# A change to a kernel

A Trainium2 kernel in raw Bass. Each change is traced through the code before it is run; then its result is given, and at the end why.

## The inputs

From the reference program:

~~~python
kernel_name = 'mk_seq_postln_d1_jaxref_r4_1a4246'
~~~

The reference program's inputs, by name, type and shape:

~~~text
L0_attn_hidden_states: float32 [16, 512, 256]
L0_attn_Wq: float32 [256, 256]
L0_attn_Wk: float32 [256, 256]
L0_attn_Wv: float32 [256, 256]
L0_attn_Wb: float32 [4, 256]
L0_attn_qconv_w: float32 [256, 4]
L0_attn_kconv_w: float32 [256, 4]
L0_attn_vconv_w: float32 [256, 4]
L0_attn_fir_short_w: float32 [4, 64, 3]
L0_attn_fir_long_w: float32 [4, 64, 63]
L0_attn_gate_w1: float32 [512, 288]
L0_attn_gate_b1: float32 [512]
L0_attn_gate_w2: float32 [16, 512]
L0_attn_log_temp: float32 [4]
L0_attn_base_bias: float32 [4, 4]
L0_attn_floor_raw: float32 [4, 4]
L0_attn_onorm_w: float32 [64]
L0_attn_Wo: float32 [256, 256]
L0_ffn_router_w: float32 [256, 8]
L0_ffn_router_b: float32 [8]
L0_ffn_we_gate: float32 [8, 256, 256]
L0_ffn_we_up: float32 [8, 256, 256]
L0_ffn_we_down: float32 [8, 256, 256]
~~~

## The kernel

This version passes the check below. Parts that the changes do not touch are left out, as marked.

~~~python
from contextlib import ExitStack
import concourse.bass as bass
from concourse import mybir
F32 = mybir.dt.float32
F32R = mybir.dt.float32r
BF16 = mybir.dt.bfloat16
U32 = mybir.dt.uint32
I32 = mybir.dt.int32
ALU = mybir.AluOpType
ACT = mybir.ActivationFunctionType
AX = mybir.AxisListType
P = 128
BATCH, SEQ, D = 16, 512, 256
HEADS, DH = 4, 64
TOKENS = BATCH * SEQ
TILES = TOKENS // P
TPB = SEQ // P
CH = D // P
# ... lines 19 to 26 left out
def need(eng, sem, value):
    if isinstance(value, int) and value <= 0:
        return
    eng.wait_ge(sem, value)
def hold(eng, sem, value):
    need(eng, sem, value)
    if not isinstance(value, int):
# ... lines 34 to 41 left out
def conv_and_fir(nc, t):
    G = BATCH * CH
    HALF = P // 2
    TB, RV, NF, XB, LAG = 8, 4, 3, 4, 4
    QUAD = OCT // 2
    OCTETS = D // OCT
    with ExitStack() as ctx:
        def sb(name, shape, dt=F32):
            return ctx.enter_context(nc.sbuf_tensor("A_" + name, shape, dt))
# ... lines 51 to 53 left out
        def sem(name):
            sems.append(nc.alloc_semaphore(name="A_" + name))
            return sems[-1]
# ... lines 57 to 65 left out
        work = sb("work", [P, XB * CH * SEQ + 2 * SEQ + 3 * (HALF + SEQ) + 3 * SEQ])
# ... lines 67 to 69 left out
        place = [0]
        def part(n):
            place[0] += n
            return work[:, place[0] - n:place[0]]
        x_t = part(XB * CH * SEQ).rearrange("p (u c n) -> p u c n", u=XB, c=CH)
# ... lines 75 to 83 left out
        x_in = [sem(f"x_in{i}") for i in range(XB)]
# ... lines 85 to 104 left out
        def turned_range(n):
            s, m = n // CH, n % CH
            return slice(m * P, (m + 1) * P), slice(s * TPB, (s + 1) * TPB)
        with nc.Block() as block:
            @block.sync
            def _(sp):
# ... lines 111 to 114 left out
                for s in range(BATCH + LAG):
                    if s < BATCH:
                        need(sp, projected, CH * (s - XB + 1))
                        sp.dma_start(x_t[:, s % XB], xd[:, :, s * SEQ:(s + 1) * SEQ]).then_inc(x_in[s % XB], 16)
                    q = s - LAG
                    if q >= 0:
                        rows = slice(q * TPB, (q + 1) * TPB)
# ... lines 122 to 168 left out
            def _(pe):
                pe.wait_ge(weights_in, 48)
                pe.wait_ge(pool_ok, 3)
                def project(n):
                    s, m = n // CH, n % CH
                    pe.wait_ge(x_in[s % XB], 16 * (s // XB + 1))
                    need(pe, taps, 3 * (n - 1))
                    for c in range(CH):
                        mm = nc.tensor.matmul(ps_x[n % 2][:], wv[:, c, m * P:(m + 1) * P],
                                              x_t[:, s % XB, c, :], start=c == 0, stop=c == CH - 1)
# ... lines 179 to 320 left out
NEXP, TOPK = 8, 2
# ... lines 322 to 330 left out
ROW = D + 8
TOK2, SECOND, LEAN = D, D + 1, D + 2
# ... lines 333 to 339 left out
def delta_and_gate(nc, t, keep):
    with ExitStack() as ctx:
        def sb(name, shape, dt=F32):
            return ctx.enter_context(nc.sbuf_tensor("B_" + name, shape, dt))
        def ps(name, shape=(P, 512)):
            return ctx.enter_context(nc.psum_tensor("B_ps_" + name, list(shape), F32))
        def sem(name):
            return ctx.enter_context(nc.semaphore("B_" + name))
# ... lines 348 to 355 left out
        before = sb("before", [P, P], BF16); ones = sb("ones", [P, P], BF16)
# ... lines 357 to 380 left out
        rl = sb("rl", [P, PT, NEXP]); mx8 = sb("mx8", [P, PT, 8]); mi8 = sb("mi8", [P, PT, 8], U32)
# ... lines 382 to 396 left out
        sl_in = [sem(f"short_long_in{i}") for i in range(2)]; x_in = [sem(f"x_in{i}") for i in range(2)]
# ... lines 398 to 431 left out
        def hp(h):
            return slice((h % 2) * DH, (h % 2 + 1) * DH)
        with nc.Block() as block:
            @block.sync
            def _(sp):
# ... lines 437 to 463 left out
                def load_x1(i):
                    hold(sp, scattered, 16 * PT * TOPK * i)
                    hold(sp, x1_out, 32 * i)
                    for b in range(2):
                        r = bass.ds(i * PT + b * TPB, TPB)
                        sp.dma_start(x1[:, b, :, 0:D], tok("x")[:, r, :]).then_inc(x_in[b], 16)
# ... lines 470 to 479 left out
                def solve_dmas(p):
                    for k in a_kept:
                        hold(sp, k, 4 * (p + 1))
                    for k in range(NBLK):
                        s = slice(k * BLK, (k + 1) * BLK)
# ... lines 485 to 488 left out
                def solved_dmas(p):
# ... lines 490 to 495 left out
                    for k in (1, 3):
                        s = slice(k * BLK, (k + 1) * BLK)
# ... lines 498 to 508 left out
                def step(i, has_prev, has_next, has_after):
                    load_xg(i, 0)
                    if has_prev:
                        store_x1(i - 1)
                    load_xg(i, 1)
                    if has_next:
                        solve_dmas(i + 1)
                    if has_after:
                        load_xa(i + 2)
                    if has_next:
                        solved_dmas(i + 1)
                    if has_next:
                        load_v(i + 1)
                    load_x1(i)
                    if has_next:
                        load_paths(i + 1)
                step(0, False, True, True)
                with sp.Fori(1, PAIRS - 2) as i:
                    step(i, True, True, True)
                step(PAIRS - 2, True, True, False)
                step(PAIRS - 1, True, False, False)
# ... lines 530 to 536 left out
            def _(pool):
# ... lines 538 to 579 left out
                def scatter(i):
                    pool.wait_ge(rt, RT * (i + 1))
                    pool.wait_ge(leaned, i + 1)
                    pool.nop(nofuse=True)
                    dispatch(pool, t, x1, slot_u, scattered)
# ... lines 585 to 590 left out
                def step(i, has_prev, has_next):
                    if has_next:
                        fill_blocks(i + 1)
                    if has_prev:
                        scatter(i - 1)
                    if has_next:
                        mask_at(i + 1)
                step(0, False, True)
                with pool.Fori(1, PAIRS - 1) as i:
                    step(i, True, True)
                step(PAIRS - 1, True, False)
                pool.wait_ge(scattered, 16 * PT * TOPK * (PAIRS - 1))
            @block.tensor
            def _(pe):
# ... lines 605 to 631 left out
                def betas(p):
                    need(pe, beta_ok, 2 * p)
                    need(pe, rn_ok, 2 * p)
                    if not isinstance(p, int) or p > 1:
# ... lines 636 to 648 left out
                def turn_k(p, j):
                    b, m = j // CH, j % CH
                    for q in range(TPB):
                        s = slice((b * TPB + q) * P, (b * TPB + q + 1) * P)
# ... lines 653 to 655 left out
                def a_products(p, jj):
                    for c in range(4):
                        s = slice((2 * jj + c // 2) * P, (2 * jj + c // 2 + 1) * P)
# ... lines 659 to 663 left out
                def at_products(p, jj):
                    for c in range(4):
                        s = slice((2 * jj + c // 2) * P, (2 * jj + c // 2 + 1) * P)
# ... lines 667 to 721 left out
                def merges(i, has_next):
# ... lines 723 to 741 left out
                    for bank, u0 in ((B4, 0), (B5, 16)):
                        for u in range(u0, u0 + 16):
                            for q in range(2):
                                s = slice(q * 64, q * 64 + 32)
# ... lines 746 to 782 left out
                def from_state(i, s):
                    pe.wait_ge(r_s, 6 * i + 2 * s)
                    for c in range(4):
                        b, m = c // 2, c % 2
                        tl = slice((b * TPB + s) * P, (b * TPB + s + 1) * P)
# ... lines 788 to 790 left out
                    for c in range(4):
                        b, m = c // 2, c % 2
                        tl = slice((b * TPB + s) * P, (b * TPB + s + 1) * P)
# ... lines 794 to 919 left out
                def rank(i):
                    pe.wait_ge(rt, RT * i + 7)
                    pe.wait_ge(rn_ok, 2 * min(i + 3, PAIRS) if isinstance(i, int) else 2 * (i + 3))
# ... lines 923 to 943 left out
                def step(i, has_prev, has_next):
                    if has_next:
                        hold(pe, x_out, 16 * (i + 1))
                        project(i + 1, 0)
                    merges(i, has_next)
                    pe.wait_ge(m_dve, 9 * (i + 1))
                    solve_rows(i, 0)
                    pe.wait_ge(m_act, 9 * (i + 1))
                    if has_prev:
                        turn_mix(i - 1)
                    recur(i, has_prev, has_next)
                    if has_next:
                        stage1b(i + 1, i - 1 if has_prev else None)
                    else:
                        router(i - 1)
                        turn_routes(i - 1)
                        rank(i - 1)
                    for b in range(2):
                        gate(i, b, has_prev, has_next)
                    if has_next:
                        at_first(i + 1)
                    for b in range(2):
                        turn_logits(i, b, has_prev, has_next)
                    if has_next:
                        at_rest(i + 1)
                step(0, False, True)
                with pe.Fori(1, PAIRS - 1) as i:
                    step(i, True, True)
                step(PAIRS - 1, True, False)
# ... lines 973 to 982 left out
            def _(act):
# ... lines 984 to 1020 left out
                def keep_routes(i):
                    act.wait_ge(rt_mm, i + 1)
                    act.wait_ge(beta_turned, min(i + 3, PAIRS) if isinstance(i, int) else i + 3)
# ... lines 1024 to 1064 left out
                def merge(i, k):
# ... lines 1066 to 1070 left out
                    if k == 0:
                        for q in range(2):
                            s = slice(q * 64, q * 64 + 32)
                            cp(z1[s, 16:32, :], c(B3[s, :]))
                    elif k == 1:
                        for q in range(2):
                            s = slice(q * 64, q * 64 + 32)
# ... lines 1078 to 1121 left out
                def lean(i):
                    act.wait_ge(rt, RT * i + 5)
                    A(x1[:].rearrange("p b t c -> p (b t) c")[:, :, LEAN], lead[:], ACT.Tanh, scale=0.5).then_inc(leaned, 1)
                def gate(i, b, has_prev):
# ... lines 1126 to 1130 left out
                    for c in range(HID_CH):
                        act.wait_ge(gate_mm, 4 * half + c + 1)
                        A(hid[:, c, :], X[c % 2][:], ACT.Gelu, bias=b1[:, c:c + 1]).then_inc(gelu_ok, 1)
                        if has_prev and b == 0 and c == 1:
                            lean(i - 1)
# ... lines 1136 to 1146 left out
                def load_solved(p):
                    hold(act, x_out, 16 * (p + 1))
                    for k in (0, 2, 1):
                        s = slice(k * BLK, (k + 1) * BLK)
# ... lines 1151 to 1153 left out
                    for k in (0, 2):
                        s = slice(k * BLK, (k + 1) * BLK)
# ... lines 1156 to 1210 left out
                def step(i, has_prev, has_next, has_after):
                    recur(i, has_prev, has_next)
                    if has_next:
                        stage1b(i + 1, i - 1 if has_prev else None)
                    else:
                        keep_routes(i - 1)
                    for b in range(2):
                        gate(i, b, has_prev)
                    if has_next:
                        keep_at(i + 1)
                    merge_and_mix(i, has_next, has_after)
                step(0, False, True, True)
                with act.Fori(1, PAIRS - 2) as i:
                    step(i, True, True, True)
                step(PAIRS - 2, True, True, False)
                step(PAIRS - 1, True, False, False)
# ... lines 1227 to 1232 left out
                lean(PAIRS - 1)
            @block.vector
            def _(dve):
# ... lines 1236 to 1251 left out
                low = slice(2 * STATS, 3 * STATS)
# ... lines 1253 to 1277 left out
                def stage1b(p, last=None, first=False):
# ... lines 1279 to 1291 left out
                    def keep_even(jj):
                        ts = slice(2 * jj, 2 * jj + 2)
# ... lines 1294 to 1311 left out
                    if last is not None:
                        place(last)
# ... lines 1314 to 1329 left out
                def merge(i, k):
# ... lines 1331 to 1335 left out
                    if k == 0:
                        for q in range(2):
                            s = slice(q * 64, q * 64 + 32)
                            cp(z1[s, 0:16, :], c(B2[s, :]))
                    elif k == 1:
                        for q in range(2):
                            s = slice(q * 64, q * 64 + 32)
# ... lines 1343 to 1360 left out
                def recur(i, has_prev, has_next):
# ... lines 1362 to 1373 left out
                    def state(s):
# ... lines 1375 to 1377 left out
                        for q in range(2):
                            hs = slice(q * DH, (q + 1) * DH)
# ... lines 1380 to 1555 left out
                def add_out(i, b):
                    dve.wait_ge(x_in[b], 16 * (i + 1))
# ... lines 1558 to 1607 left out
                def place(i):
                    c = RT * i
                    o4 = oh[:].rearrange("p (t k) e -> p t k e", k=TOPK)
                    dve.wait_ge(ranked, i + 1)
                    V.tensor_tensor(rk[:], SM[:, 2 * P:2 * P + PT * NEXP].rearrange("p (t e) -> p t e", e=NEXP),
                                    base8[:].unsqueeze(1).to_broadcast([P, PT, NEXP]), ALU.add).then_inc(rt, 1)
                    dve.wait_ge(rt, c + 8)
                    V.tensor_tensor(o4, o4, rk[:].unsqueeze(2).to_broadcast([P, PT, TOPK, NEXP]), ALU.mult).then_inc(rt, 1)
                    dve.wait_ge(rt, c + 9)
                    V.tensor_reduce(slot_f[:], oh[:], AX.X, ALU.add).then_inc(rt, 1)
                    dve.wait_ge(rt, c + 10)
                    dve.nop(nofuse=True)
                    V.tensor_copy(slot_u[:], slot_f[:]).then_inc(rt, 1)
                    V.tensor_reduce(m_sum[:], m_bf[:].rearrange("p t e -> p e t"), AX.X, ALU.add).then_inc(rt, 1)
                    dve.wait_ge(rt, c + 12)
                    V.tensor_tensor(m_acc[:], m_acc[:], m_sum[:], ALU.add).then_inc(rt, 1)
                for g in range(5):
                    taps_of(0, g)
                stage1b(0, first=True)
                solver(0)
                taps_of(1, 0)
                first_rows(0)
                for k in range(5):
                    merge(0, k)
                def step(i, has_prev, has_next, has_after):
                    recur(i, has_prev, has_next)
                    if has_next:
                        stage1b(i + 1, i - 1 if has_prev else None)
                        solver(i + 1)
                    else:
                        choose(i - 1)
                        stats(i)
                        place(i - 1)
                    merge_and_mix(i, has_next, has_after)
                step(0, False, True, True)
                with dve.Fori(1, PAIRS - 2) as i:
                    step(i, True, True, True)
                step(PAIRS - 2, True, True, False)
                step(PAIRS - 1, True, False, False)
                end = PAIRS - 1
                for b in range(2):
                    add_out(end, b)
                    row_stats(end, b)
                scale_norm(end)
                choose(end)
                place(end)
EXTRA = NEXP
NMOE = TOKENS * TOPK // P + EXTRA
SPARE = NEXP * CAP
GU = 2 * D
def experts_and_combine(nc, t, keep):
    with ExitStack() as ctx:
        def sb(name, shape, dt=F32):
            return ctx.enter_context(nc.sbuf_tensor("C_" + name, shape, dt))
        def ps(name):
            return ctx.enter_context(nc.psum_tensor("C_ps_" + name, [P, 512], F32))
        def sem(name):
            return ctx.enter_context(nc.semaphore("C_" + name))
        m_acc = keep["m_acc"]
        def parts(name, shape):
            return [sb(f"{name}_{x}", shape, F32R) for x in ("high", "low")]
        wide, narrow = NEXP * CH * GU, NEXP * CH * D
        w_parts = parts("w", [P, wide + narrow])
        wgu = [w[:, 0:wide].rearrange("p (e c n) -> p e c n", e=NEXP, c=CH) for w in w_parts]
        wd = [w[:, wide:].rearrange("p (e c n) -> p e c n", e=NEXP, c=CH) for w in w_parts]
        PRODUCTS = ((0, 0), (0, 1), (1, 0))
        WP = 6
        ident = sb("ident", [P, P]); ones = sb("ones", [P, P], BF16); zero = sb("zero", [P, NEXP + EXTRA, ROW]); inowhere = sb("inowhere", [P, NEXP + EXTRA], I32)
        i8 = sb("i8", [P, NEXP], I32); it = sb("it", [P, NMOE], I32); i64 = sb("i64", [P, TILES], I32)
        ip = sb("ip", [P, 1], I32)
        f8 = sb("f8", [P, NEXP]); ft = sb("ft", [P, NMOE]); f64 = sb("f64", [P, TILES]); fp = sb("fp", [P, 1])
        cnt = sb("cnt", [P, NEXP]); gt = sb("gt", [P, NEXP, TILES]); tiles = sb("tiles", [P, NEXP])
        below = sb("below", [P, NEXP, NEXP]); tbase = sb("tbase", [P, NEXP]); tend = sb("tend", [P, NEXP])
# ... lines 1681 to 1689 stand in the diff
        YB = 10
        FRONT = 12
        spent = [w[:].bitcast(F32) for w in w_parts]
        per_part = (wide + narrow) // (G4 * TOPK * D)
        def gx(g):
            if g < FRONT:
                flat = keep["area"][:, g * G4 * D:(g + 1) * G4 * D]
            else:
                at = (YB - per_part) * G4 * TOPK * D + (g - FRONT) * G4 * D
                flat = spent[1][:, at:at + G4 * D]
            return flat.rearrange("p (t c) -> p t c", t=G4)
        def gy(g):
            part, at = divmod(g % YB, per_part)
            return spent[part][:, at * G4 * TOPK * D:(at + 1) * G4 * TOPK * D].rearrange("p (t c) -> p t c", t=G4)
        lbn = sb("lbn", [P, 2, G4, 6]); mv = sb("mv", [P, 2, G4, 2]); rstd = sb("rstd", [P, 2, G4]); shift = sb("shift", [P, 2, G4])
        eps = sb("eps", [P, 1])
        ps_x = [ps(f"x{i}") for i in range(2)]; ps_g = [ps(f"g{i}") for i in range(2)]
        ps_a = [ps(f"a{i}") for i in range(2)]; ps_y = [ps(f"y{i}") for i in range(2)]
        w_in, pool_c, idx, counted = keep["experts_in"], sem("pool_const"), sem("tables"), sem("counted")
        tiles_ok, pads_ok, dest_ok = sem("tiles_ok"), sem("pads_ok"), sem("dest_ok")
        zero_ok, normed, rest = sem("zero_ok"), sem("normed"), sem("last_rows")
        zeroed, spare_ok = sem("pads_zeroed"), sem("spare_zeroed")
        x_in = [sem(f"x_in{i}") for i in range(XB)]; w_high, w_low, x_low, a_low = sem("w_high"), sem("w_low"), sem("x_low"), sem("a_low")
        y_out = [sem(f"y_out{i}") for i in range(2)]
        x_turned, x_kept, gu_mm, silu_ok, act_ok = (sem(n) for n in ("x_turned", "x_kept", "gu_mm", "silu_ok", "act_ok"))
        a_turned, a_kept, y_mm, y_kept = (sem(n) for n in ("a_turned", "a_kept", "y_mm", "y_kept"))
        gy_in = [sem(f"gy_in{i}") for i in range(YB)]; front_in, gx_in = sem("front_in"), [sem(f"gx_in{i}") for i in range(groups - FRONT)]
        fin, rooted, scaled = sem("final_dve"), sem("final_rooted"), sem("final_scaled")
        out_ok = sem("out")
        FIN = 2 + 2 * G4
        PL = 4
        xs = t["xs_d"]
        ytok = t["y_d"][0:TOPK * TOKENS].rearrange("(t p k) c -> p t (k c)", p=P, k=TOPK)
        tok = lambda n: t[n].rearrange("(t p) c -> p t c", p=P)
        with nc.Block() as block:
            @block.sync
            def _(sp):
                sp.wait_ge(zero_ok, 4)
                for k in range(EXTRA):
                    sp.dma_start(xs[SPARE + k * P:SPARE + (k + 1) * P, :], zero[:, NEXP + k]).then_inc(spare_ok, 16)
                sp.wait_ge(pads_ok, 1)
                for e in range(NEXP):
                    row = sp.value_load(pad_i[0:1, e:e + 1], min_val=0, max_val=NEXP * CAP - P)
                    sp.dma_start(xs[bass.ds(row, P), :], zero[:, e]).then_inc(zeroed, 16)
                sp.wait_ge(rest, 16 * PT * TOPK)
                sp.wait_ge(tiles_ok, 2)
                sp.wait_ge(zeroed, 16 * NEXP)
                sp.wait_ge(spare_ok, 16 * EXTRA)
                def load(j, q):
                    hold(sp, x_turned, j - XB + 1)
                    hold(sp, placed, PL // 2 * (j - XB) + PL - q % 2 * PL // 2)
                    row = sp.value_load(xrow_i[0:1, bass.ds(j, 1)], min_val=0, max_val=SPARE + (EXTRA - 1) * P)
                    sp.dma_start(xb[:, q], xs[bass.ds(row, P), :]).then_inc(x_in[q], 16)
                for q in range(XB):
                    load(q, q)
                with sp.Fori(1, NMOE // XB) as i:
                    for q in range(XB):
                        load(XB * i + q, q)
                def load_y(g):
                    if g >= YB:
                        sp.wait_ge(fin, FIN * (g - YB) + 2)
                    sp.dma_start(gy(g), ytok[:, g * G4:(g + 1) * G4, :]).then_inc(gy_in[g % YB], 16)
                for u in range(2):
                    sp.wait_ge(y_out[u], 16 * NMOE // 2)
                for g in range(YB):
                    load_y(g)
                for g in range(FRONT, groups):
                    sp.dma_start(gx(g), tok("x1_d")[:, g * G4:(g + 1) * G4, :]).then_inc(gx_in[g - FRONT], 16)
                for g in range(YB, groups):
                    load_y(g)
            @block.gpsimd
            def _(pool):
                pool.iota(i8[:], [[1, NEXP]], base=0, channel_multiplier=0).then_inc(pool_c, 1)
                pool.iota(it[:], [[1, NMOE]], base=0, channel_multiplier=0).then_inc(pool_c, 1)
                pool.iota(i64[:], [[P, TILES]], base=0, channel_multiplier=0).then_inc(pool_c, 1)
                pool.iota(ip[:], [[0, 1]], base=0, channel_multiplier=1).then_inc(pool_c, 1)
                pool.iota(inowhere[:], [[P, NEXP + EXTRA]], base=TOPK * TOKENS, channel_multiplier=1).then_inc(pool_c, 1)
                dispatch(pool, t, keep["x1"], keep["slot_u"], rest)
                pool.memset(ident[:], 0.0).then_inc(pool_c, 1)
                pool.wait_ge(pool_c, 6)
                pool.affine_select(out=ident[:], in_=ident[:], compare_op=ALU.not_equal, fill=1.0, base=0,
                                   pattern=[[-1, P]], channel_multiplier=1).then_inc(pool_c, 1)
                def scatter(j, u, q):
                    hold(pool, dest_ok, j + 1)
# ... lines 1774 to 1782 stand in the diff
            def _(pe):
                mm = nc.tensor.matmul
                pe.wait_ge(zero_ok, 1)
                mm(ps_y[0][:, 0:NEXP], ones[:], m_acc[:], start=True, stop=True).then_inc(counted, 1)
                pe.wait_ge(w_low, WP)
                pe.wait_ge(pool_c, 7)
                pe.wait_ge(tiles_ok, 2)
                def turn_x(j, q):
                    u = q % 2
                    pe.wait_ge(x_in[q], 16 // XB * (j - q) + 16)
                    need(pe, x_low, j - 1)
                    for c in range(CH):
                        w = nc.tensor.transpose(ps_x[u][:, c * P:(c + 1) * P], xb[:, q, c * P:(c + 1) * P], ident[:])
                    w.then_inc(x_turned, 1)
                def experts(j):
                    both = pe.value_load(ex_i[0:1, bass.ds(j, 1)], min_val=0, max_val=NEXP * NEXP - 1)
                    return both % NEXP, both // NEXP
                def products(out, left, right, u, e, done):
                    n_ = 0
                    for c in range(CH):
                        for lp, rp in PRODUCTS:
                            w = mm(out, left[lp][:, u, c, :], right[rp][:, bass.ds(e, 1), c, :], start=n_ == 0,
                                   stop=n_ == CH * len(PRODUCTS) - 1)
                            n_ += 1
                    w.then_inc(done, 1)
                def gate_up(j, u, e):
                    pe.wait_ge(x_low, j + 1)
                    need(pe, act_ok, j - 1)
                    products(ps_g[u][:], xt, wgu, u, e, gu_mm)
                def turn_act(j, u):
                    pe.wait_ge(act_ok, j + 1)
                    need(pe, a_low, j - 1)
                    for c in range(CH):
                        w = nc.tensor.transpose(ps_a[u][:, c * P:(c + 1) * P], av[:, u, c * P:(c + 1) * P], ident[:])
                    w.then_inc(a_turned, 1)
                def down(j, u, e):
                    pe.wait_ge(a_low, j + 1)
                    need(pe, y_kept, j - 1)
                    products(ps_y[u][:, 0:D], avt, wd, u, e, y_mm)
                turn_x(0, 0)
                turn_x(1, 1)
                gate_up(0, 0, experts(0)[0])
                def step(j, q):
                    u = q % 2
                    e, e_down = experts(j)
                    if not isinstance(j, int) or j > 2:
                        down(j - 3, 1 - u, e_down)
                    if not isinstance(j, int) or j + 1 < NMOE:
                        turn_x(j + 1, (q + 1) % XB)
                    if not isinstance(j, int) or j > 1:
                        turn_act(j - 2, u)
                    gate_up(j, u, e)
                for j in range(1, 3 + XB):
                    step(j, j % XB)
                with pe.Fori(1, NMOE // XB - 1) as i:
                    for k in range(XB):
                        step(XB * i + 3 + k, (3 + k) % XB)
                for j in range(NMOE - XB + 3, NMOE):
                    step(j, j % XB)
                for j in range(NMOE - 3, NMOE):
                    if j > NMOE - 3:
                        turn_act(j, j % 2)
                    down(j, j % 2, experts(j)[0])
            @block.scalar
            def _(act):
                A = nc.scalar.activation
                act.wait_ge(w_in, 16 * 3 * NEXP)
                for k in range(WP):
                    piece = slice(k * (wide + narrow) // WP, (k + 1) * (wide + narrow) // WP)
                    A(w_parts[0][:, piece], keep["area"][:, piece], ACT.Copy).then_inc(w_high, 1)
                def keep_x(j, u):
                    act.wait_ge(x_turned, j + 1)
                    need(act, gu_mm, j - 1)
                    A(xt[0][:, u].rearrange("p c n -> p (c n)"), ps_x[u][:, 0:D], ACT.Copy).then_inc(x_kept, 1)
                def keep_a(j, u):
                    act.wait_ge(a_turned, j + 1)
                    need(act, y_mm, j - 1)
                    A(avt[0][:, u].rearrange("p c n -> p (c n)"), ps_a[u][:, 0:D], ACT.Copy).then_inc(a_kept, 1)
                def silu(j, u):
                    act.wait_ge(gu_mm, j + 1)
                    need(act, act_ok, j - 1)
                    A(sg[:, u], ps_g[u][:, 0:D], ACT.Silu).then_inc(silu_ok, 1)
                def keep_y(j, u, q):
                    act.wait_ge(y_mm, j + 1)
                    if not isinstance(j, int) or j > 1:
                        act.wait_ge(y_out[u], 8 * (j - u))
                    act.wait_ge(placed, PL // 2 * (j - q % 2) + PL)
                    A(yb[:, u], ps_y[u][:, 0:D], ACT.Copy, scale=share[:, q:q + 1]).then_inc(y_kept, 1)
                def step(j, q):
                    u = q % 2
                    if not isinstance(j, int) or j + 1 < NMOE:
                        keep_x(j + 1, 1 - u)
                    if not isinstance(j, int) or j > 1:
# ... lines 1876 to 1900 stand in the diff
                def norm(g):
                    act.wait_ge(scaled, 2 * (g + 1))
                    for j in range(G4):
                        w = A(gx(g)[:, j], gx(g)[:, j], ACT.Identity, bias=shift[:, g % 2, j:j + 1],
                              scale=rstd[:, g % 2, j:j + 1])
                    w.then_inc(normed, 1)
                def store(g):
                    act.wait_ge(normed, g + 1)
                    act.dma_start(tok("out")[:, g * G4:(g + 1) * G4, :], gx(g)).then_inc(out_ok, 16)
                for g in range(groups):
                    root(g)
                    if g:
                        norm(g - 1)
                        store(g - 1)
                norm(groups - 1)
                store(groups - 1)
                act.wait_ge(out_ok, 16 * groups)
            @block.vector
            def _(dve):
                V = nc.vector
                count = [0]
                def then(ins):
                    ins.then_inc(idx, 1)
                    count[0] += 1
                    dve.wait_ge(idx, count[0])
                V.memset(ones[:], 1.0).then_inc(zero_ok, 1)
                V.memset(zero[:], 0.0).then_inc(zero_ok, 1)
                dve.wait_ge(pool_c, 5)
                bc = lambda x, d, shape: x.unsqueeze(d).to_broadcast(shape)
                V.memset(eps[:], 1e-5).then_inc(idx, 1)
                V.tensor_copy(f8[:], i8[:]).then_inc(idx, 1)
                V.tensor_copy(ft[:], it[:]).then_inc(idx, 1)
                V.tensor_copy(f64[:], i64[:]).then_inc(idx, 1)
                V.tensor_copy(fp[:], ip[:]).then_inc(idx, 1)
                count[0] = 5
                dve.wait_ge(zero_ok, 2)
                V.tensor_copy(zero[:, :, TOK2], inowhere[:]).then_inc(zero_ok, 1)
                V.memset(zero[:, :, SECOND:SECOND + 1], -1.0).then_inc(zero_ok, 1)
                dve.wait_ge(counted, 1)
                then(V.tensor_copy(cnt[:], ps_y[0][:, 0:NEXP]))
                then(V.scalar_tensor_tensor(pad[:], f8[:], float(CAP), cnt[:], ALU.mult, ALU.add))
                V.tensor_copy(pad_i[:], pad[:]).then_inc(pads_ok, 1)
                s = [P, NEXP, TILES]
                then(V.tensor_tensor(gt[:], bc(cnt[:], 2, s), bc(f64[:], 1, s), ALU.is_gt))
                then(V.tensor_reduce(tiles[:], gt[:], AX.X, ALU.add))
                s = [P, NEXP, NEXP]
                then(V.tensor_tensor(below[:], bc(f8[:], 2, s), bc(f8[:], 1, s), ALU.is_gt))
                then(V.tensor_tensor(below[:], below[:], bc(tiles[:], 1, s), ALU.mult))
                then(V.tensor_reduce(tbase[:], below[:], AX.X, ALU.add))
                then(V.tensor_tensor(tend[:], tbase[:], tiles[:], ALU.add))
                s = [P, NMOE, NEXP]
                then(V.tensor_tensor(ge[:], bc(ft[:], 2, s), bc(tend[:], 1, s), ALU.is_ge))
                then(V.tensor_reduce(ex[:], ge[:], AX.X, ALU.add))
                then(V.tensor_scalar(exc[:], ex[:], float(NEXP - 1), None, ALU.min))
                then(V.tensor_copy(exb[:, 0:3], exc[:, 0:3]))
                then(V.scalar_tensor_tensor(exb[:, 3:NMOE], exc[:, 0:NMOE - 3], float(NEXP), exc[:, 3:NMOE], ALU.mult, ALU.add))
                V.tensor_copy(ex_i[:], exb[:]).then_inc(tiles_ok, 1)
                then(V.tensor_tensor(ge[:], ge[:], bc(tiles[:], 1, s), ALU.mult))
                then(V.tensor_reduce(tb[:], ge[:], AX.X, ALU.add))
                then(V.tensor_tensor(tb[:], ft[:], tb[:], ALU.subtract))
                then(V.tensor_scalar(xrow[:], ex[:], float(CAP), None, ALU.mult))
                V.scalar_tensor_tensor(xrow_i[:], tb[:], float(P), xrow[:], ALU.mult, ALU.add).then_inc(tiles_ok, 1)
                def gated(j, u):
                    dve.wait_ge(silu_ok, j + 1)
                    need(dve, a_turned, j - 1)
                    V.tensor_tensor(av[:, u], sg[:, u], ps_g[u][:, D:GU], ALU.mult).then_inc(act_ok, 1)
                def low_x(j, u):
                    dve.wait_ge(x_kept, j + 1)
                    need(dve, gu_mm, j - 1)
                    flat = lambda x: x[:, u].rearrange("p c n -> p (c n)")
                    V.tensor_tensor(flat(xt[1]), ps_x[u][:, 0:D], flat(xt[0]), ALU.subtract).then_inc(x_low, 1)
                def low_a(j, u):
                    dve.wait_ge(a_kept, j + 1)
                    need(dve, y_mm, j - 1)
# ... lines 1975 to 1987 stand in the diff
                    dve.wait_ge(placed, n + 2)
                    V.tensor_tensor(dest[:, two], other[:, two], xb[:, q:q + 2, TOK2], ALU.add).then_inc(dest_ok, 2)
                    V.tensor_tensor(other[:, two], other[:, two], lean, ALU.mult).then_inc(placed, 1)
                    dve.wait_ge(placed, n + 3)
                    V.tensor_tensor(share[:, two], even[:, two], other[:, two], ALU.add).then_inc(placed, 1)
                for k in range(WP):
                    piece = slice(k * (wide + narrow) // WP, (k + 1) * (wide + narrow) // WP)
                    dve.wait_ge(w_high, k + 1)
                    V.tensor_tensor(w_parts[1][:, piece], keep["area"][:, piece], w_parts[0][:, piece],
                                    ALU.subtract).then_inc(w_low, 1)
# ... lines 1998 to 2003 stand in the diff
                    if not isinstance(j, int) or j > 1:
# ... lines 2005 to 2011 stand in the diff
                    for k in range(XB):
# ... lines 2013 to 2019 stand in the diff
                    c, u = FIN * g, g % 2
                    if g < FRONT:
                        dve.wait_ge(front_in, 16 * FRONT)
                    else:
                        dve.wait_ge(gx_in[g - FRONT], 16)
                    dve.wait_ge(gy_in[g % YB], 16 * (g // YB + 1))
                    for k in range(TOPK):
                        if k:
                            dve.wait_ge(fin, c + 1)
                        V.tensor_tensor(gx(g), gx(g), gy(g)[:, :, k * D:(k + 1) * D], ALU.add).then_inc(fin, 1)
                    dve.wait_ge(fin, c + 2)
                    for j in range(G4):
                        V.bn_stats(lbn[:, u, j], gx(g)[:, j]).then_inc(fin, 1)
                    need(dve, normed, g - 1)
                    for j in range(G4):
                        dve.wait_ge(fin, c + 2 + j + 1)
                        V.bn_aggr(mv[:, u, j], lbn[:, u, j]).then_inc(fin, 1)
                def combined(g):
                    u = g % 2
                    dve.wait_ge(rooted, g + 1)
                    V.reciprocal(rstd[:, u], rstd[:, u]).then_inc(scaled, 1)
                    dve.wait_ge(scaled, 2 * g + 1)
                    V.scalar_tensor_tensor(shift[:, u], mv[:, u, :, 0], -1.0, rstd[:, u], ALU.mult, ALU.mult).then_inc(scaled, 1)
                for g in range(groups):
                    combine(g)
                    if g:
                        combined(g - 1)
                combined(groups - 1)
def post_norm_layer(nc, t):
    t = dict(t)
    for name, shape in (
        ("v_d", (TOKENS, D)), ("short_d", (TOKENS, D)), ("long_d", (HEADS, P // 2, 2 * TILES * DH)), ("x1_d", (TOKENS, D)),
        ("scr_a", (NBLK, BLK, UNITS, BLK)), ("scr_x", (P, BLK, BLK)), ("scr_xt", (P, BLK, BLK)),
        ("xs_d", (SPARE + EXTRA * P, ROW)), ("y_d", (TOPK * TOKENS + (NEXP + EXTRA) * P, D)),
    ):
        t[name] = nc.dram_tensor(name, shape, F32, kind="Internal").ap()
    conv_and_fir(nc, t)
    with ExitStack() as ctx:
        def sb(name, shape, dt=F32):
            return ctx.enter_context(nc.sbuf_tensor(name, shape, dt))
        area = sb("area", [P, 3 * UNITS * P])
        wgu = area[:, 0:NEXP * CH * GU].rearrange("p (e c n) -> p e c n", e=NEXP, c=CH)
        wd = area[:, NEXP * CH * GU:NEXP * CH * (GU + D)].rearrange("p (e c n) -> p e c n", e=NEXP, c=CH)
        keep = {
            "area": area, "wgu": wgu, "wg": wgu[:, :, :, 0:D], "wu": wgu[:, :, :, D:GU], "wd": wd,
            "experts_in": ctx.enter_context(nc.semaphore("experts_in")),
            "x1": sb("x1", [P, 2, TPB, ROW]), "slot_u": sb("slot_u", [P, PT * TOPK], U32),
            "m_acc": sb("m_acc", [P, NEXP], BF16),
        }
        delta_and_gate(nc, t, keep)
        experts_and_combine(nc, t, keep)
def kernel(**inputs):
    import numpy as np
    import concourse.bacc as bacc
    from concourse.bass_utils import run_bass_kernel_spmd
    def arr(name):
        return np.asarray(inputs[name])
    def turned(name):
        return np.ascontiguousarray(arr(name).T)
    def lanes(w):
        return np.pad(w, ((0, 0), (0, LANE - w.shape[1])))
    x = np.ascontiguousarray(arr("L0_attn_hidden_states").reshape(TOKENS, D))
    fir_long = np.zeros((D, FPAD), x.dtype)
    fir_long[:, P // 2 + 1:P // 2 + 1 + FIR] = arr("L0_attn_fir_long_w").reshape(D, FIR)
    fir_long = np.ascontiguousarray(fir_long.reshape(2, D // OCT, OCT // 2, FPAD).transpose(1, 3, 0, 2))
    arrays = {
        "x": x, "xT": np.ascontiguousarray(x.T),
        "WqT": turned("L0_attn_Wq"), "WkT": turned("L0_attn_Wk"), "WvT": turned("L0_attn_Wv"),
# ... lines 2088 to 2105 left out
~~~

## The check

Each version is built for the chip and then run in the instruction-level simulator with its race detector on. The run must end, and the outputs must be finite and agree with the reference within bounds. A version can fail by a data race, a semaphore race, a deadlock, NaN or inf, wrong values, a read of memory that it has not written, or a refusal by the build. The simulator fills memory that was never written with NaN and refuses most reads of bytes that still belong to an earlier tile. The race detector takes semaphore waits and drains, with what follows from them, as order. Queue order serves between TensorE's matmuls and transposes, except in the row-tile case below; on another engine it does not order a compute instruction's write after an earlier compute instruction's read, whatever the distance. It also counts as data races, when nothing orders them, two engines on one PSUM bank and 32-partition quadrant, reads included; two matmuls from different row tiles of one tiling mode into one bank and quadrant; and two Pool instructions in which different Q7 cores both read or both write the same 16 partitions, the cores being counted from each operand's start partition. A wait on an engine's compute instruction covers its earlier compute instructions. Most reads of SBUF or PSUM bytes last written under another tensor's name are refused, padding included.

## Change 1, to the kernel above

~~~diff
--- before.py
+++ after.py
@@ -1681,9 +1681,9 @@
         ge = sb("ge", [P, NMOE, NEXP]); ex = sb("ex", [P, NMOE]); tb = sb("tb", [P, NMOE])
         xrow = sb("xrow", [P, NMOE]); xrow_i = sb("xrow_i", [P, NMOE], I32); ex_i = sb("ex_i", [P, NMOE], I32); exc = sb("exc", [P, NMOE]); exb = sb("exb", [P, NMOE])
         pad = sb("pad", [P, NEXP]); pad_i = sb("pad_i", [P, NEXP], I32)
-        share = sb("share", [P, 4]); even = sb("even", [P, 4]); other = sb("other", [P, 4])
         XB = 8
-        xb = sb("xb", [P, XB, ROW]); dest = sb("dest", [P, 4], U32); placed = sem("placed"); xt = parts("xt", [P, 2, CH, P]); sg = sb("sg", [P, 2, D]); av = sb("av", [P, 2, D])
+        share = sb("share", [P, XB]); even = sb("even", [P, XB]); other = sb("other", [P, XB])
+        xb = sb("xb", [P, XB, ROW]); dest = sb("dest", [P, XB], U32); placed = sem("placed"); xt = parts("xt", [P, 2, CH, P]); sg = sb("sg", [P, 2, D]); av = sb("av", [P, 2, D])
         avt = parts("avt", [P, 2, CH, P]); yb = sb("yb", [P, 2, D])
         G4 = 4
         groups = TILES // G4
@@ -1774,9 +1774,9 @@
                     hold(pool, y_kept, j + 1)
                     pool.indirect_dma_start(t["y_d"][:, :], bass.IndirectOffsetOnAxis(ap=dest[:, q:q + 1], axis=0),
                                             yb[:, u], None).then_inc(y_out[u], 16)
-                with pool.Fori(0, NMOE // 4) as i:
-                    for q in range(4):
-                        scatter(4 * i + q, q % 2, q)
+                with pool.Fori(0, NMOE // XB) as i:
+                    for q in range(XB):
+                        scatter(XB * i + q, q % 2, q)
                 for u in range(2):
                     pool.wait_ge(y_out[u], 16 * NMOE // 2)
             @block.tensor
@@ -1876,25 +1876,27 @@
                         keep_a(j - 2, u)
                     silu(j, u)
                     if not isinstance(j, int) or j > 1:
-                        keep_y(j - 2, u, (q + 2) % 4)
+                        keep_y(j - 2, u, (q + XB - 2) % XB)
                 keep_x(0, 0)
                 keep_x(1, 1)
                 silu(0, 0)
                 for j in range(1, 4):
-                    step(j, j % 4)
+                    step(j, j)
                 act.wait_ge(w_low, WP)
                 for g in range(FRONT):
                     act.dma_start(gx(g), tok("x1_d")[:, g * G4:(g + 1) * G4, :]).then_inc(front_in, 16)
-                    step(2 * g + 4, 2 * g % 4)
-                    step(2 * g + 5, (2 * g + 1) % 4)
-                with act.Fori(FRONT // 2 + 1, NMOE // 4 - 1) as i:
-                    for q in range(4):
-                        step(4 * i + q, q)
-                for j in range(NMOE - 4, NMOE):
-                    step(j, j % 4)
+                    for j in (2 * g + 4, 2 * g + 5):
+                        step(j, j % XB)
+                for j in range(2 * FRONT + 4, 4 * XB):
+                    step(j, j % XB)
+                with act.Fori(4, NMOE // XB - 1) as i:
+                    for q in range(XB):
+                        step(XB * i + q, q)
+                for j in range(NMOE - XB, NMOE):
+                    step(j, j % XB)
                 for j in (NMOE - 2, NMOE - 1):
                     keep_a(j, j % 2)
-                    keep_y(j, j % 2, j % 4)
+                    keep_y(j, j % 2, j % XB)
                 def root(g):
                     act.wait_ge(fin, FIN * (g + 1))
                     A(rstd[:, g % 2], mv[:, g % 2, :, 1], ACT.Sqrt, bias=eps[:, 0:1]).then_inc(rooted, 1)
@@ -1975,13 +1977,12 @@
                     flat = lambda x: x[:, u].rearrange("p c n -> p (c n)")
                     V.tensor_tensor(flat(avt[1]), ps_a[u][:, 0:D], flat(avt[0]), ALU.subtract).then_inc(a_low, 1)
                 def place(j, q):
-                    d = q % 4
-                    dve.wait_ge(x_in[q], 16 // XB * (j - q) + 16)
-                    dve.wait_ge(x_in[q + 1], 16 // XB * (j - q) + 16)
-                    if not isinstance(j, int) or j > 3:
+                    for k in range(2):
+                        dve.wait_ge(x_in[q + k], 16 // XB * (j - q) + 16)
+                    if not isinstance(j, int) or j >= XB:
                         for u in range(2):
-                            dve.wait_ge(y_out[u], 8 * (j - d % 2) - 16)
-                    two, lean = slice(d, d + 2), xb[:, q:q + 2, LEAN]
+                            dve.wait_ge(y_out[u], 8 * (j - q % 2) + 16 - 8 * XB)
+                    two, lean = slice(q, q + 2), xb[:, q:q + 2, LEAN]
                     n = j // 2 * PL if isinstance(j, int) else j * (PL // 2)
                     V.tensor_tensor(other[:, two], xb[:, q:q + 2, SECOND], ex[:, bass.ds(j, 2)], ALU.is_equal).then_inc(placed, 1)
                     V.tensor_scalar(even[:, two], lean, -0.5, 0.5, ALU.mult, ALU.add).then_inc(placed, 1)
@@ -1998,6 +1999,7 @@
                 low_x(0, 0)
                 low_x(1, 1)
                 gated(0, 0)
+                place(0, 0)
                 def step(j, k):
                     if not isinstance(j, int) or j + 1 < NMOE:
                         low_x(j + 1, (k + 1) % 2)
@@ -2005,7 +2007,7 @@
                         low_a(j - 2, k % 2)
                     gated(j, k % 2)
                     if k % 2 == 0:
-                        place(j - 2, (k + XB - 2) % XB)
+                        place(j, k)
                 for j in range(1, 3 + XB):
                     step(j, j % XB)
                 with dve.Fori(1, NMOE // XB - 1) as i:
@@ -2013,7 +2015,6 @@
                         step(XB * i + 3 + k, (3 + k) % XB)
                 for j in range(NMOE - XB + 3, NMOE):
                     step(j, j % XB)
-                place(NMOE - 2, XB - 2)
                 for j in (NMOE - 2, NMOE - 1):
                     low_a(j, j % 2)
                 def combine(g):
~~~

### Trace

1. The diff, hunk by hunk.
   - Buffers: `share`, `even`, `other` and `dest` grow from 4 to `XB` = 8 columns. The three `sb` lines move below `XB = 8`.
   - Pool: the scatter loop becomes `Fori(0, NMOE // XB)` over 8 slots, indexing `dest[:, q]`.
   - ACT: `keep_y` takes slot `(q + XB - 2) % XB`. The steps are regrouped, and the `Fori` is now (4, NMOE // XB - 1).
   - DVE `place`: the slot is `q` rather than `q % 4`, and the `y_out` wait becomes `8 * (j - q % 2) + 16 - 8 * XB`, from j >= 8.
   - DVE order: `place(0, 0)` is added after `gated(0, 0)`, `step` calls `place(j, k)` rather than `place(j - 2, ...)`, and the final `place(NMOE - 2, XB - 2)` is removed.

2. Space. Bytes per partition:
   - `w` is 2 x 12288 x 4 = 98304. The casts read `keep["area"]` over all 12288 columns, so it counts at least 49152; `UNITS` is in left-out lines, and 32 units (banks from u0 = 0 and 16) give exactly that. `zero` is 16 x 264 x 4 = 16896. `ident` and `ones` are 768. `x1`, `slot_u` and `m_acc` are 8544. Running total 173664.
   - Integer tables 928, float tables 864, `cnt` to `tend` 2432, `ge` 4352, seven 544-byte tables 3808, pads 64: 186112.
   - `xb` 8448, `xt` and `avt` 8192, `sg`, `av` and `yb` 6144: 208896. Norm tables 352: 209248.
   - The four changed buffers are 4 x 32 = 128, giving 209376. The usable size, by the Trainium skill's SBUF page, is about 208 KiB = 212992. About 3600 bytes remain, and growth is at most 64.

3. Loop coverage. NMOE = 8192 x 2 / 128 + 8 = 136, and 136 / 8 = 17 exactly.
   - Pool: 17 x 8 = 136 scatters, each with j % 8 = q.
   - ACT: 1..3, then g = 0..11 gives 4..27, `range(28, 32)` gives 28..31, `Fori(4, 16)` gives 32..127, and the tail gives 128..135. Nothing is missed or doubled.
   - DVE steps: 1..10, `Fori(1, 16)` gives 11..130, and the tail gives 131..135. Even j gives places 2, 4, ..., 134. With `place(0, 0)` that makes 68 pairs, so `dest_ok` ends at 136 and `placed` at 272. The removed last call is covered by step 134.

4. Slot agreement. Does each reader see the slot its writer filled?
   - ACT step 2 keeps tile 0 with (2 + 6) % 8 = 0. Step 9 (q = 1) keeps tile 7 with slot 7. Step 32 (q = 0) keeps tile 30 with slot 6, and 30 % 8 = 6. The tail keeps 134 and 135 with slots 6 and 7.
   - DVE `place(134, 6)` writes `slice(6, 8)` and reads `xb[:, 6:8]`. An even slot never exceeds 6, so the slice stays inside 8 columns.
   - In the register loop j = 8i + 3 + k and the slot is (3 + k) % 8, so parities match and `k % 2 == 0` picks even tiles. The slots agree everywhere.

5. Can `place` overwrite `dest` or `share` still in use? `place(8, 0)` waits for both `y_out` at 8 x 8 + 16 - 64 = 16. `y_out[0]` = 16 is scatter 0 and `y_out[1]` = 16 is scatter 1, exactly the old users of columns 0 and 1. At j = 66 the wait is 480 = 30 increments, tiles 0..58 on the even side and 1..59 on the odd, and 58, 59 are j - 8, j - 7. At j = 134 the wait is 1024 = 64 increments, reaching tiles 126 and 127. The thresholds are exact. For j = 2, 4, 6 the columns are fresh and skipping is sound. Scatter j - 8 waited on `y_kept`, so ACT's read of that `share` column is covered too.

6. Could increments of a later scatter meet that wait early? The skill's DMA page warns that two DMAs in flight on one semaphore let partial counts add up. Scatter j - 6 uses the same `y_out[u]` as j - 8. It needs `y_kept` of j - 6, and that `keep_y` first runs `act.wait_ge(y_out[u], 8 * (j - u))`, which for tile j - 6 demands all earlier scatters of that parity, j - 8 included. At most one scatter is in flight per semaphore, so count 8j - 48 means tile j - 8 has landed.

7. `even` and `other` on reuse. Their last reader is the `share` write, which makes `placed` n + 4. `keep_y` waits for 2 (j - q % 2) + 4 = n + 4, `y_kept` follows, then the scatter, then `y_out`, which DVE waits on before rewriting. That closes the wrap-around. Inside one call, the `dest` write reads `other` and the next instruction rewrites it. Both sit behind the same wait at n + 2, and this adjacent pair is untouched; the edit alters only which columns it names.

8. Inputs of the earlier `place`. `place(0, 0)` waits for `x_in[0]` and `x_in[1]` at 16, which `load(0, 0)` and `load(1, 1)` supply without any `placed` need. `ex` was finished through `then`, which waits on `idx`. `place(66, 2)` waits 2 x 64 + 16 = 144 = 9 loads, tiles 2, 10, ..., 66. The refill `load(74, 2)` holds for `x_turned` 67 and `placed` 2 x 66 + 4 = 136, which is the end of `place(66)`. `load(75, 3)` holds for 2 x 67 + 4 - 2 = 136 as well. Neither `xb` slot is overwritten before its read, and `x_in` gets no surplus increment.

9. Deadlock. `place(j)` sits on DVE at step j and needs the scatter of tile j - 7.
   - That scatter needs `keep_y(j - 7)` in ACT step j - 5, after `down(j - 7)`, the first work of PE step j - 4. It needs `a_low` from DVE step j - 5. PE step j - 5 before it needs `x_low` through tile j - 4, from DVE step j - 5. ACT step j - 5 needs `gu_mm` of tile j - 5 and `x_turned` of tile j - 4, both from PE step j - 5. All DVE parts precede step j.
   - `keep_y(j - 7)` needs `placed` of a pair issued at DVE step j - 8 or j - 7, also past. `x_in[q + 1]` needs tile j + 1 loaded, hence `x_turned` j - 6 and places up to the pair at j - 8. At j = 8 this asks for `x_turned` 2 and `placed` 4, both supplied early.
   
   No cycle forms.

10. Phase ends. Pool and SP still wait for `16 * NMOE // 2` = 1088 on each `y_out`, which is 68 scatters. The front loads stay behind `act.wait_ge(w_low, WP)`, so `area` is free. Column slices and dtypes remain legal on the same engines.

11. Weighing. The riskiest new access is the DVE rewrite of `dest` and `share` eight tiles later, closed by the exact 8j - 48 wait together with ACT's serialising wait on `y_out[u]`. No hunk leaves an unordered access, a missed tile or a cycle. What remains is the modest space margin and the left-out lines. The forecast is a pass.

Verdict before the run: it passes the check (chance of passing: 92 in 100).

### Result

The version passed the check.

## Why change 1 passed

A near version failed with a data race:

~~~text
RaceCondition: Single-core race (core 0)
WRITE(C_dest) without proper synchronization with prior op READ(C_dest) that updates C_y_out0 to 48, but this WRITE only waited on C_y_out0 >= 32.
Prior Instruction I-9885 :  PL DMACopy out=[dt.float32@y_d_set:[[256, 18432], [1, 256]]] in=[dt.float32@C_yb_set:[[512, 128], [1, 256]], dt.uint32@C_dest_set:[[8, 128], [1, 1]], R[Pool_last_index_9883]] queue=qPoolDynamic mode=Copy oob_is_err=True cce_op=AluOpType.bypass single_packet=False ant_dge_precooked=False  update:S[C_y_out0]+=16
[cut]
~~~

From that version to this one:

~~~diff
--- before.py
+++ after.py
@@ -1775,7 +1775,7 @@
                     pool.indirect_dma_start(t["y_d"][:, :], bass.IndirectOffsetOnAxis(ap=dest[:, q:q + 1], axis=0),
                                             yb[:, u], None).then_inc(y_out[u], 16)
-                with pool.Fori(0, NMOE // 4) as i:
-                    for q in range(4):
-                        scatter(4 * i + q, q % 2, q)
+                with pool.Fori(0, NMOE // XB) as i:
+                    for q in range(XB):
+                        scatter(XB * i + q, q % 2, q)
                 for u in range(2):
                     pool.wait_ge(y_out[u], 16 * NMOE // 2)
~~~

The riskiest point is reuse of `dest`. The rule comes from the code: the scatter of tile j must read the column that `place` filled, and `place` may refill a column only after that scatter. Here `place` writes `slice(q, q + 2)` and Pool runs `scatter(XB * i + q, q % 2, q)`, both with period 8. `place(8, 0)` waits for `y_out` at 8 * 8 + 16 - 64 = 16, which covers tiles 0 and 1, the last readers of columns 0 and 1.

The near version kept `scatter(4 * i + q, q % 2, q)`, so tile 4 read column 0. Its completion is the third on `y_out[0]`, the message's 48. The conflicting write is likely that of `place(8, 0)`; the message does not name its column. Its own wait is 16, but `gated(8, 0)` follows `silu(8, 0)`, which follows `keep_y(4, 0, 4)` and its `8 * (j - u)` = 32. That fits "only waited on C_y_out0 >= 32". The printed pitch of 8 shows the wide `dest`. The eight-slot Pool loop removes the mismatch.

On a chip the near version would also send tile 4 to rows held in tile 0's column (not run).

The trace in hindsight. The forecast was right. Steps 3 to 6 decided it: they match Pool's slots to `place` and recount the `y_out` thresholds.

Step 1 is false in "The three `sb` lines move below": one line, holding three buffers, moves. Step 9 is false in "needs `x_low` through tile j - 4, from DVE step j - 5": `gate_up(j - 5)` waits for count j - 4, which is tile j - 5, produced in DVE step j - 6. The need is weaker, so its conclusion stands.

Step 7 left the adjacent read and rewrite of `other` without a closing reason; the run reports no race there but does not explain the order. The space estimate in step 2 rested partly on a guess at `UNITS`; the build accepted it.

To carry over. When a ring of slots is lengthened, check that every producer and consumer, including the DMA loop on another engine, uses the new period, and recount the reuse wait against the tile that last read each slot.
